# A change to a kernel

A Trainium2 kernel in raw Bass. Each change is traced through the code before it is run; then its result is given, and at the end why.

## The inputs

From the reference program:

~~~python
kernel_name = 'mk_xattn_ffn_d2_seqx_r4_9ff374'
~~~

The reference program's inputs, by name, type and shape:

~~~text
x: float32 [2, 512, 1024]
ctx_4096: float32 [2, 1024, 1024]
mask_BxSxS2_ff0: float32 [2, 512, 1024]
L0_xattn_x1_scale: float32 [1]
L0_xattn_x1_zp: float32 [1]
L0_xattn_x2_scale: float32 [1]
L0_xattn_x2_zp: float32 [1]
L0_ffn_W: float32 [1024, 1024]
L0_ffn_b: float32 [1024]
L0_ffn_A: float32 [8, 16, 1024]
L0_ffn_B: float32 [8, 1024, 16]
L0_ffn_router_W: float32 [8, 1024]
L0_ffn_router_b: float32 [8]
L1_xattn_wq: float32 [1024, 4096]
L1_xattn_wk: float32 [1024, 1024]
L1_xattn_wv: float32 [1024, 1024]
L1_xattn_wo: float32 [4096, 1024]
L1_ffn_W_up: float32 [1024, 1024]
L1_ffn_gate_w: float32 [4, 1024]
L1_ffn_expert_bias: float32 [4]
L1_ffn_lora_A: float32 [4, 8, 1024]
L1_ffn_lora_B: float32 [4, 1024, 8]
~~~

## The kernel

This version passes the check below. Parts that the changes do not touch are left out, as marked.

~~~python
from contextlib import ExitStack
import concourse.bass as bass
from concourse import mybir
F32 = mybir.dt.float32
F32R = mybir.dt.float32r
BF16 = mybir.dt.bfloat16
F16 = mybir.dt.float16
I32 = mybir.dt.int32
ALU = mybir.AluOpType
ACT = mybir.ActivationFunctionType
AX = mybir.AxisListType.X
MAGIC = 12582912.0
EPS = 1e-5
LOWEST = -3.4028234663852886e38
class Signal:
    def __init__(self, nc, ctx, name, order, step=1):
        self.sem = ctx.enter_context(nc.semaphore(name))
        self.step = step
        self.value = {key: (n + 1) * step for n, key in enumerate(order)}
        self.last = len(order) * step
    def __getitem__(self, key):
        return self.value[key]
def fl(ap):
    return ap.rearrange("p a b -> p (a b)")
def f32(ap):
    return ap.bitcast(F32)
def mm3(e, dst, lh, ll, rh, rl, start, stop):
    e.matmul(dst, ll, rh, start=start, stop=False)
    e.matmul(dst, lh, rl, start=False, stop=False)
    return e.matmul(dst, lh, rh, start=False, stop=stop)
def build(nc, A, out):
    with ExitStack() as ctx:
        build_in(nc, ctx, A, out)
RAW = (
    "w0:0 c0:1 c1:2 w1:0 c2:1 c3:2 c4:0 c5:1 c6:2 c7:0 w2:1 x0:2 w3:0 w4:1 x1:2 w5:0 x2:2 w6:1 x3:2 w7:0 x4:2 w8:1 "
    "x5:2 w9:0 x6:2 w10:1 x7:2 w11:0 w12:1 x8:2 w13:0 w14:1 x9:2 w15:0 w16:1 c8:2 w17:0 c9:1 c10:2 c11:1 c12:2 c13:0 "
    "c14:1 c15:2 w18:0 w19:1 x10:2 w20:0 w21:1 x11:2 w22:0 x12:2 w23:1 x13:2 w24:0 x14:2 w25:1 x15:2 w26:0 w27:1 "
    "w28:0 w29:1 w30:0 c16:2 w31:1 c17:0 c18:2 c19:1 c20:3 c21:0 c22:2 c23:1 w32:3 w33:0"
)
RAW_SLOT = {key: int(slot) for key, slot in (one.split(":") for one in RAW.split())}
RAW_ORDER = list(RAW_SLOT)
RAW_BEFORE = {}
for _slot in range(4):
    _in = [key for key in RAW_ORDER if RAW_SLOT[key] == _slot]
    RAW_BEFORE.update(zip(_in[1:], _in))
SPLIT_ORDER = (
    ["w0", "c0", "c1", "w1", "c2", "c3", "c4", "c5", "c6", "c7"] + [f"w{n}" for n in range(2, 17)]
    + ["c8", "c9", "c10", "w17", "c11", "c12", "c13", "c14", "c15"] + [f"w{n}" for n in range(18, 27)]
    + ["c16", "w27", "w28", "w29", "w30", "w31", "c17", "c18", "c19", "c20", "c21", "c22", "c23", "w32", "w33"]
)
LO_ON_POOL = [f"w{n}" for n in range(4, 32, 2) if n != 18]
LO_ON_DVE = [key for key in SPLIT_ORDER if key not in LO_ON_POOL]
KS = [s for s in range(64) if s // 2 % 2 == 1]
VS = [s for s in range(64) if s // 2 % 2 == 0]
KV_BANKS = [0, 1, 2, 3, 6]
WO_LAG = 14
TURN_BANKS = [5, 4, 6]
LNS = [(stage, i) for stage in "xfh" for i in range(8)] + [("y", i) for i in range(4, 8)]
LN_AT = {key: n for n, key in enumerate(LNS)}
TEMP = {("x", i): (0, 1, 2, 0)[i % 4] for i in range(8)}
TEMP.update({("f", i): (0, 1, 2, 0, 2, 0, 4, 3)[i] for i in range(8)})
TEMP.update({("h", i): (1, 2, 4, 3, 1, 2, 0, 1)[i] for i in range(8)})
TEMP.update({("r", 0): 1, ("r", 1): 0})
L0_TEMP = [1, 2, 1, 2, 1, 2, 1, 2]
L0_BANKS = [7, 4, 5]
FFN_BANKS = [[0, 1], [2, 6], [3, 4]] + [[0, 1], [2, 3]] * 2 + [[0, 1]]
W_ORDER = [("q", n) for n in range(9)]
for _p in range(1, 65):
    W_ORDER += [("q", 2 * _p + 7)] if _p < 61 else []
    W_ORDER += [("o", _p - 1, 0), ("o", _p - 1, 1)]
    W_ORDER += [("q", 2 * _p + 8)] if _p < 60 else []
W_AT = {key: n for n, key in enumerate(W_ORDER)}
W_SLOT = [n % 4 if n < 8 else n % 8 if n < 248 else 2 + (n - 248) % 6 for n in range(len(W_ORDER))]
W_BEFORE = {n: max([m for m in range(n) if W_SLOT[m] == W_SLOT[n]], default=None) for n in range(len(W_ORDER))}
H4_STATS_AT = {(40, 1): 0, (41, 1): 1, (42, 1): 2, (43, 1): 3}
H4_NORM_AT = {(46, 1): 0, (48, 1): 1, (50, 1): 2, (52, 1): 3}
# ... lines 77 to 84 stand in the diff
SQUARES = range(145)
H_SCALE = 1024.0
def build_in(nc, ctx, A, out):
    def alloc(stack, name, shape, dt=F32):
        return stack.enter_context(nc.sbuf_tensor(name, shape, dt))
    def signal(name, order, step=1):
        return Signal(nc, ctx, name, list(order), step)
    ps = ctx.enter_context(nc.psum_tensor("ps", [128, 8, 512], F32))
    k_d = nc.dram_tensor("k_scratch", [16, 128, 2, 1024], F16, kind="Internal").ap()
    v_d = nc.dram_tensor("v_scratch", [16, 128, 2, 1024], F16, kind="Internal").ap()
    h_d = nc.dram_tensor("h_scratch", [2, 128, 4, 2, 2, 512], F16, kind="Internal").ap()
    x2_d = nc.dram_tensor("x2_scratch", [8, 128, 1024], F32, kind="Internal").ap()
    x3_d = nc.dram_tensor("x3_scratch", [8, 128, 1024], F32, kind="Internal").ap()
    def bank(b):
        return ps[:, b, :]
    def pair(b):
        return fl(ps[:, b:b + 2, :])
    identf = alloc(ctx, "identf", [128, 128])
    sm = alloc(ctx, "sm", [128, 4, 20])
    scal = alloc(ctx, "scal", [128, 16])
    small = alloc(ctx, "small", [128, 176])
    vsc = alloc(ctx, "vsc", [128, 24])
    vso = alloc(ctx, "vso", [128, 16])
    twos = alloc(ctx, "twos", [128, 128])
    squares = alloc(ctx, "squares", [128, 146])
    sc = alloc(ctx, "sc", [128, 64])
    ksq = alloc(ctx, "ksq", [128, 26])
    kst = alloc(ctx, "kst", [128, 40])
    ksc = alloc(ctx, "ksc", [128, 16])
    more = ExitStack()
    araw2 = alloc(more, "araw2", [128, 4, 512])
    raw3b = alloc(more, "raw3b", [128, 1024])
    ag = alloc(more, "ag", [128, 8, 2, 36], F16)
    more.close()
    scan = alloc(ctx, "scan", [128, 7, 512])
    x_lo = alloc(ctx, "x_lo", [128, 4, 1024])
    one = ExitStack()
    raw = alloc(one, "raw", [128, 3, 1024])
    spare = alloc(one, "spare", [128, 2, 1024], F32R)
    x_hi = alloc(one, "x_hi", [128, 4, 1024])
    slots = alloc(one, "slots", [128, 8, 2, 1024], F32R)
    wh = alloc(one, "wh", [128, 2, 1024], F32R)
    wl = alloc(one, "wl", [128, 2, 1024], F32R)
    cosk = alloc(one, "cosk", [128, 1024])
    sink = alloc(one, "sink", [128, 1024])
    u_sb = alloc(one, "u_sb", [128, 2, 512])
    t_sb = alloc(one, "t_sb", [128, 512])
    staged = ExitStack()
    hst = alloc(staged, "hst", [128, 2, 2, 512], F16)
    staged.close()
    khl = alloc(one, "khl", [128, 2, 2, 512], F16)
    land = ExitStack()
    raw4 = alloc(land, "raw4", [128, 1024])
    land.close()
    junk = alloc(one, "junk", [128, 1024], BF16)
    alloc(one, "junk_pad", [128, 1024], F16)
# ... lines 141 to 157 left out
    two = ExitStack()
# ... lines 159 to 175 left out
    h4a = alloc(two, "h4a", [128, 1024])
# ... lines 177 to 183 left out
    h4p = alloc(two, "h4p", [128, 2048], F16)
# ... lines 185 to 191 left out
    raw3a = alloc(three, "raw3a", [128, 1024])
# ... lines 193 to 208 left out
    g_sb = alloc(three, "g_sb", [128, 2, 104])
    eb = alloc(three, "eb", [128, 8])
    three.close()
    def turned(H):
        return pT[:, 1 - H % 2, :, :]
    def h2(k, hl):
        return h2s[:, :, hl, k, :]
    def x_tile(i):
        return x_lo[:, i, :] if i < 4 else x_hi[:, i - 4, :]
    def slot(c, hl):
        s = c % 9
        if s == 6:
            return spare[:, hl, :]
        return slots[:, s if s < 6 else s - 1, hl, :]
    def sums():
        return ctab[:, 512:1024].bitcast(F16)
    def vhl(o, hl):
        return vhl_sb[:, o, hl, :]
    def temp(key):
        t = TEMP[key]
        return tmp[:, t, :] if t < 3 else (cosk if t == 3 else sink)[:, :]
    def split_dst(key, hl):
        n = int(key[1:])
        if key[0] == "c":
            return slot(n, hl)
        return (wl if hl else wh)[:, n % 2, :]
    def raw_at(key):
        return raw[:, RAW_SLOT[key], :] if RAW_SLOT[key] < 3 else raw4[:, :]
    def raw_src(key):
        n = int(key[1:])
        if key[0] == "x":
            return A["ctx"][n // 8, n % 8]
        if key[0] == "c":
            return A["ctxT"][n // 8, n % 8] if n < 16 else A["W"][n - 16]
        if n < 32:
            return A["wv" if n % 2 == 0 else "wk"][n % 16 // 2]
        return A["loraA"] if n == 32 else A["loraB"]
    def hT(k, hl):
        return (hTa if k < 4 else hTb if k < 6 else hTc)[:, :, hl, k % 4 if k < 6 else k - 6, :]
    def hT_part(w):
        return hTa[:, :, :, 2 * w:2 * w + 2, :] if w < 2 else (hTb if w == 2 else hTc)[:, :, :, :, :]
    def w_raw(n):
        r = W_SLOT[n]
        return araw[:, r, :] if r < 4 else araw2[:, r - 4, :]
    def w_dst(key, hl):
        if key[0] == "q":
            return (wql if hl else wqh)[:, key[1] % 6, :]
        return (wol if hl else woh)[:, key[1] % 4, key[2], :]
    def w_src(key):
        if key[0] == "q":
            return A["wq"][key[1] // 2 % 32, :, key[1] % 2 * 512:key[1] % 2 * 512 + 512]
        head = (2 * (key[1] // 2) + key[2]) % 32
        return A["wo"][head, :, key[1] % 2 * 512:key[1] % 2 * 512 + 512]
    def up(k, hl):
        if 0 < k < 4:
            return up_wq[:, k - 1, hl, :]
        return {0: up_hc[:, 1, hl, :], 4: up_hb[:, hl, :], 5: up_cs[:, hl, :], 6: up_ha[:, hl, :], 7: up_hc[:, 0, hl, :]}[k]
# ... lines 266 to 272 stand in the diff
        return h4t(i).rearrange("p a b -> p (a b)").bitcast(F32)
    def x3(i):
        return mask[:, i, :] if i < 4 else xa[:, i - 4, :]
    def h4(i):
        return h4a[:, :] if i < 4 else psb[:, i % 2, :]
    def h4_planes(i):
        return h4p[:, :] if i < 4 else pp[:, i % 2, :]
    def turn_bank(start):
        return TURN_BANKS[start % 3]
    def value_bank(H):
        return turn_bank(2 * H + 2) if H < 62 else (6, 4)[H - 62]
    def query_bank(H):
        return turn_bank(2 * H - 5) if H > 2 else 7 - H % 2
    def output_bank(m):
        return 0 if m > 241 and m % 2 else 7
    def steps():
        for s in range(64):
            if s % 32 == 0:
                yield [0 + s, 1 + s, 2 + s, 3 + s]
            elif s % 32 > 3:
                yield [s]
    def group_order(group):
        if len(group) == 1:
            return [(k, s) for k in range(8) for s in group]
        first, second = group[:2], group[2:]
        out = [(0, s) for s in first]
        for k in range(1, 8):
            out += [(k, s) for s in first] + [(k - 1, s) for s in second]
        return out + [(7, s) for s in second]
    def halves_done(s):
        return [s - 2, s - 1] if s % 4 == 2 else []
    X_NORM_AT = {0: 0, 8: 1, 12: 2, 16: 3, 25: 4, 36: 5, 40: 6, 44: 7}
    X_QUANTISE_AT = {6: 0, 10: 1, 14: 2, 18: 3, 26: 4, 38: 5, 42: 6, 46: 7}
    A_TURN_AT = {10: 0, 14: 1, 18: 2, 22: 3, 29: 4, 41: 5, 45: 6, 50: 7}
    C_LOAD_AT = {4: 1, 6: 2, 8: 3, 10: 4, 12: 5, 14: 6, 16: 7, 20: 8, 24: 9, 38: 11, 40: 12, 42: 13, 44: 14, 46: 15}
    C_QUANTISE_AT = {0: 0, 5: 1, 7: 2, 9: 3, 11: 4, 13: 5, 15: 6, 17: 7, 25: 8, 27: 9, 37: 10, 39: 11, 41: 12, 43: 13,
                     45: 14, 47: 15}
    L0_AT = {24: 0, 53: 1}
    SUM_AT = {21: 0, 51: 1}
    FFN_NORM_AT = {49: 0, 55: 1, 57: 2, 59: 3}
    FFN_TURN_AT = {56: 0, 58: 1}
    BIAS_AT = {56: 0, 57: 1, 60: 2, 61: 3}
    KEY_SUM_AT = {0: 0, 5: 1, 9: 2, 13: 3, 17: 4, 21: 5, 25: 6, 29: 7, 32: "c1"}
    quantised = []
    for n in range(64):
        if n in C_QUANTISE_AT:
            quantised.append(("x", C_QUANTISE_AT[n]))
        if n in X_QUANTISE_AT:
            quantised.append(("a", X_QUANTISE_AT[n]))
    h_tiles = [("h", i) for i in range(8)]
    heads = range(64)
    t_kv = signal("t_kv", [k for s in range(64) for k in ([(s, j) for j in range(7)] if s % 32 == 31 else []) + [s]])
    t_atr = signal("t_atr", range(8))
    t_l0 = signal("t_l0", [k for b in range(2) for k in [(b, "c", 0), (b, "c", 1)] + [(b, n) for n in range(8)]])
    t_htr = signal("t_htr", [("f", i) for i in range(8)] + h_tiles)
    t_kc = signal("t_kc", [*range(8), "c1"])
    t_rt = signal("t_rt", ["w", 0, 1, "v"])
# ... lines 330 to 332 left out
    t_q = signal("t_q", [(H, w) for H in range(64) for w in range(4)])
# ... lines 334 to 366 left out
    v_olo = signal("v_olo", heads)
    v_xa = signal("v_xa", range(256))
    v_h4 = signal("v_h4", range(8))
    v_us = signal("v_us", range(10))
    v_h4l = signal("v_h4l", range(8))
    v_g = signal("v_g", [(i, j) for i in range(8) for j in range(6)])
    v_z = signal("v_z", range(8))
    v_zl = signal("v_zl", range(8))
    v_y = signal("v_y", [(i, nh) for i in range(8) for nh in range(2)])
    v_lbz = signal("v_lbz", ["lbr"])
    v_zz = signal("v_zz", ["zs"])
    a_hi = signal("a_hi", SPLIT_ORDER)
    a_vh = signal("a_vh", VS)
    a_kq = signal("a_kq", [("c", c) for c in range(8)] + [*range(8)] + [("c", c) for c in range(8, 16)])
    a_khi = signal("a_khi", KS + [(i, j) for i in range(8) for j in range(2)])
    a_sqrt = signal("a_sqrt", [*range(24), "y", *range(24, 28)])
    a_rs = signal("a_rs", range(8))
    a_q = signal("a_q", range(16))
    a_a1T = signal("a_a1T", range(8))
    a_h2 = signal("a_h2", range(8))
    a_sq = signal("a_sq", [*SQUARES])
    a_rt = signal("a_rt", range(2))
    a_ts = signal("a_ts", range(2))
    a_whi = signal("a_whi", range(len(W_ORDER)))
    a_qhi = signal("a_qhi", heads)
    a_exp = signal("a_exp", range(256))
    a_ph = signal("a_ph", range(256))
    a_o = signal("a_o", heads)
    a_up = signal("a_up", range(8))
    a_ag = signal("a_ag", ["ag"])
    a_lb = signal("a_lb", ["lb"])
    a_h4 = signal("a_h4", range(8))
    a_g = signal("a_g", range(8))
    a_z = signal("a_z", range(8))
    p_lo = signal("p_lo", LO_ON_POOL)
    p_ku = signal("p_ku", KS)
    p_klo = signal("p_klo", KS)
    p_cs = signal("p_cs", [n for n in range(16) if n % 8])
    p_xb = signal("p_xb", range(8))
    p_wlo = signal("p_wlo", range(len(W_ORDER)))
    p_qu = signal("p_qu", heads)
    p_qlo = signal("p_qlo", heads)
    p_ws = signal("p_ws", range(len(W_ORDER)))
    p_up = signal("p_up", range(8))
    p_ag = signal("p_ag", ["ag"])
    p_lb = signal("p_lb", ["lb"])
    d_raw = [signal(f"d_raw{r}", [k for k in RAW_ORDER if RAW_SLOT[k] == r], 16) for r in range(4)]
    d_const = {n: signal(f"d_{n}", [n], 16) for n in ("scal", "bias", "ag", "lb", "eb")}
    d_unit = signal("d_unit", ["identf", "identb", "onesb"], 16)
    d_tab = signal("d_tab", ["cosk", "sink", "rw", "rb", "cosq", "sinq"], 16)
    d_x = [signal(f"d_x{i}", ["load", "store"] if i > 3 else ["load"], 16) for i in range(8)]
    d_khl = [signal(f"d_khl{o}", [s for s in KS if s % 2 == o] + [("h", i) for i in range(8)], 16)
             for o in range(2)]
    d_vhl = [signal(f"d_vhl{o}", [s for s in VS if s % 2 == o], 16) for o in range(2)]
    d_pt = [signal(f"d_pt{i}", heads, 16) for i in range(4)]
    d_h = [signal(f"d_h{w}", range(2), 16) for w in range(4)]
# ... lines 423 to 430 stand in the diff
    d_m = [signal(f"d_m{i}", [0, 1, "x3"], 16) for i in range(4)]
    d_xa = [signal(f"d_xa{i}", [1], 16) for i in range(4)]
    d_xs = [signal(f"d_xs{i}", [0], 16) for i in range(4)]
    d_h4 = [signal(f"d_h4{i}", ["x3", i, i + 4], 16) for i in range(4)]
    d_y = [[signal(f"d_y{sl}{nh}", [i for i in range(8) if i % 2 == sl], 16) for nh in range(2)] for sl in range(2)]
    def lo_done(e, key):
        if key[0] == "x":
            e.wait_ge(v_bq.sem, v_bq[key])
        elif key in LO_ON_DVE:
            e.wait_ge(v_lo.sem, v_lo[key])
        else:
            e.wait_ge(p_lo.sem, p_lo[key])
    def up_done(e, k):
        e.wait_ge(p_up.sem, p_up[k])
    def weights_split(e):
        e.wait_ge(p_lo.sem, p_lo.last)
        e.wait_ge(v_lo.sem, v_lo.last)
    def sync_program(e):
        def load_raw(key):
            if key in RAW_BEFORE:
                lo_done(e, RAW_BEFORE[key])
            r = RAW_SLOT[key]
            e.dma_start(raw_at(key), raw_src(key)).then_inc(d_raw[r].sem, 16)
        def load(name, dst):
            e.dma_start(dst, A[name]).then_inc(d_const[name].sem, 16)
        def store(s):
            o = s % 2
            dst = (k_d if s in KS else v_d)[s // 32 * 8 + s % 32 // 4, :, :, o * 512:o * 512 + 512]
            if s in KS:
                e.wait_ge(p_klo.sem, p_klo[s])
                e.dma_start(dst, khl[:, o, :, :]).then_inc(d_khl[o].sem, 16)
            else:
                e.wait_ge(v_klo.sem, v_klo[s])
                e.dma_start(dst, vhl_sb[:, o, :, :]).then_inc(d_vhl[o].sem, 16)
        for key in ("w0", "c0", "c1", "w1", "c2", "c3", "c4", "c5", "c6", "c7"):
            load_raw(key)
        e.dma_start(cosk[:, :], A["cosk"]).then_inc(d_tab.sem, 16)
        e.dma_start(sink[:, :], A["sink"]).then_inc(d_tab.sem, 16)
        load("scal", scal[:, 0:4])
        load_raw("w2")
        load_raw("x0")
        load_raw("w3")
        for i in range(4):
            e.dma_start(x_tile(i), A["x"][i]).then_inc(d_x[i].sem, 16)
        e.dma_start(identf[:, :], A["identf"]).then_inc(d_unit.sem, 16)
        e.dma_start(identb[:, :], A["identb"]).then_inc(d_unit.sem, 16)
        e.dma_start(onesb[:, :], A["onesb"]).then_inc(d_unit.sem, 16)
        def load_square(n):
            if n > 6:
                e.wait_ge(a_sq.sem, a_sq[n - 7])
            if n == 80:
                e.dma_start(scan[:, n % 7, 0:288], A["ag"]).then_inc(d_scan[n].sem, 16)
                return
            w, m = (A["wq"], n) if n < 64 else (A["up"], n - 64) if n < 80 else (A["wo"], n - 81)
            e.dma_start(scan[:, n % 7, :], w[m // 2, :, m % 2 * 512:m % 2 * 512 + 512]).then_inc(d_scan[n].sem, 16)
        for group in steps():
            s = group[0]
            n = s // 2
            if len(group) > 1:
# ... lines 490 to 497 left out
                if s == 0:
                    for i in range(4, 8):
                        e.dma_start(x_tile(i), A["x"][i]).then_inc(d_x[i].sem, 16)
# ... lines 501 to 516 left out
            if s == 62:
                load_raw("c19")
                e.wait_ge(a_kq.sem, a_kq.last)
                load_raw("c20")
            if s == 55:
                e.wait_ge(v_l0.sem, v_l0[1, 7, 1])
                e.dma_start(ctab[:, :], A["bias"]).then_inc(d_const["bias"].sem, 16)
                e.dma_start(small[:, 64:128], A["rw"]).then_inc(d_tab.sem, 16)
                e.dma_start(small[:, 40:56], A["rb"]).then_inc(d_tab.sem, 16)
# ... lines 526 to 529 left out
            if s - 1 in KS:
                store(s - 1)
            if s in C_LOAD_AT:
                load_raw(f"x{C_LOAD_AT[s]}")
            for m in range(81):
                if SQUARE_LOAD_STEP[m] == s:
                    load_square(m)
        load_raw("c21")
        store(63)
        for key in ("c22", "c23", "w32", "w33"):
            load_raw(key)
        def store_x2(i):
            e.wait_ge(v_x2.sem, v_x2[i, 1])
            e.dma_start(x2_d[i], x_tile(i)).then_inc(d_x[i].sem, 16)
        def store_h(tile):
            b, i = tile // 4, tile % 4
            for j in range(2):
                e.wait_ge(v_klo.sem, v_klo[tile, j])
                e.dma_start(h_d[b, :, i, j, :, :], hst[:, j, :, :]).then_inc(d_khl[j].sem, 16)
        def load_w(key):
            n = W_AT[key]
            if W_BEFORE[n] is not None:
                e.wait_ge(p_wlo.sem, p_wlo[W_BEFORE[n]])
            elif n > 7:
                e.wait_ge(a_sq.sem, a_sq.last)
            e.dma_start(w_raw(n), w_src(key)).then_inc(d_ar[W_SLOT[n]].sem, 16)
        def load_h(b, w):
            e.wait_ge(d_khl[w // 2].sem, d_khl[w // 2]["h", 4 * b + 3])
            e.dma_start(hT_part(w), h_d[b, :, :, w // 2, :, w % 2 * 256:w % 2 * 256 + 256].rearrange(
                "p i l (k t) -> p i l k t", k=2)).then_inc(d_h[w].sem, 16)
        def load_k(G):
            if G < 16:
                if G > 1:
                    e.wait_ge(t_s.sem, t_s[16 * (G - 2) + 15])
                e.dma_start(ksb[:, G % 2, :, :], k_d[G]).then_inc(d_k[G % 2].sem, 16)
        def load_v(G):
            if G < 16:
                if G > 1:
                    e.wait_ge(t_av.sem, t_av[4 * (G - 2) + 3])
                e.dma_start_transpose(vsb[:, G % 2, :, :], v_d[G].rearrange("p a b -> p (a b)")).then_inc(d_v[G % 2].sem, 16)
        def turn_p(n):
            H, i = n // 4, n % 4
            e.wait_ge(v_pl.sem, v_pl[n])
            if H > 1:
                e.wait_ge(t_av.sem, t_av[H - 2])
            e.dma_start_transpose(turned(H)[:, :, i * 128:i * 128 + 128], pp[:, n % 3, :]).then_inc(d_pt[i].sem, 16)
        def load_mask(b, i):
            e.dma_start(mask[:, i, :], A["mask"][b * 4 + i]).then_inc(d_m[i].sem, 16)
        def load_x3(i):
            e.wait_ge(d_xs[i].sem, d_xs[i][0])
            e.dma_start(x3_first(i), x3_d[i]).then_inc(d_h4[i].sem, 16)
        def load_x3_again(i):
            e.dma_start(mask[:, i, :], x3_d[i]).then_inc(d_m[i].sem, 16)
        def turn_h4(i):
            e.wait_ge(v_h4l.sem, v_h4l[i])
            if i > 3:
# ... lines 586 to 598 stand in the diff
        weights_split(e)
        for n in range(4):
            load_w(("q", n))
        for n in range(88, 130):
            load_square(n)
        for i in range(4):
            store_h(i)
            for n in (range(130, 136), range(136, 141), range(141, 145), [])[i]:
                load_square(n)
            if i == 1:
                store_x2(4)
                store_x2(5)
        e.wait_ge(t_lt.sem, t_lt[1])
        e.wait_ge(t_fm.sem, t_fm[5, 1])
        load_h(0, 0)
        load_h(0, 1)
        store_h(4)
        e.wait_ge(v_h.sem, v_h["h", 5])
        for i in (4, 5):
            e.wait_ge(d_x[i].sem, d_x[i]["store"])
        load_h(0, 2)
        e.wait_ge(t_htr.sem, t_htr["h", 3])
        load_h(0, 3)
        store_h(5)
        for n in range(4, 6):
            load_w(("q", n))
        e.dma_start(cosq[:, :], A["cosq"]).then_inc(d_tab.sem, 16)
        e.dma_start(sinq[:, :], A["sinq"]).then_inc(d_tab.sem, 16)
        store_x2(6)
        e.wait_ge(t_fl.sem, t_fl.last)
        for o in range(2):
            e.wait_ge(d_khl[o].sem, d_khl[o][62 + o])
            e.wait_ge(d_vhl[o].sem, d_vhl[o].last)
        load_k(0)
        for i in range(3):
            load_mask(0, i)
        store_h(6)
        load_w(("q", 6))
        load_mask(0, 3)
        load_v(0)
        store_x2(7)
        store_h(7)
        load_w(("q", 7))
        e.wait_ge(t_htr.sem, t_htr.last)
        turn_p(0)
        for p in range(68):
            if p % 4 == 0:
                load_k(p // 4 + 1)
            for w in range(4):
                t = 4 * p + w
                if (p, w) == (0, 3):
                    for o in range(2):
                        e.wait_ge(d_khl[o].sem, d_khl[o].last)
                if t + 1 < 256:
                    turn_p(t + 1)
                if t == 0:
# ... lines 655 to 657 left out
                elif w == 0 and p < 60:
                    load_w(("q", 2 * p + 9))
                elif w == 3 and p < 59:
# ... lines 661 to 663 left out
                if 115 <= t < 119:
                    e.wait_ge(t_q.sem, t_q[31, t - 115])
                    load_h(1, t - 115)
                if (p, w) in UP_LOAD_AT:
                    load_up(UP_LOAD_AT[p, w])
# ... lines 669 to 688 left out
            if p == 63:
                e.wait_ge(v_max.sem, v_max.last)
                for i in range(4):
                    load_x3_again(i)
            if p == 64:
                e.wait_ge(t_av.sem, t_av.last)
# ... lines 695 to 702 left out
        for sl in range(2):
            for nh in range(2):
                e.wait_ge(d_y[sl][nh].sem, d_y[sl][nh].last)
    def tensor_program(e):
# ... lines 707 to 727 left out
        def key_squares(key):
            if key == 0:
                e.wait_ge(v_scal.sem, v_scal[0])
            elif key == "c1":
# ... lines 732 to 745 left out
        def a_turn(tile):
# ... lines 747 to 749 left out
            if tile == 0:
                e.wait_ge(d_unit.sem, d_unit.last)
# ... lines 752 to 759 left out
        def sum_product(b):
            e.wait_ge(p_cs.sem, p_cs[8 * b + 7])
            e.wait_ge(v_kc.sem, v_kc["c1" if b else 4, 0])
            if b == 0:
                e.wait_ge(d_unit.sem, d_unit.last)
# ... lines 765 to 769 left out
        def l0_product(b):
            e.wait_ge(a_a1T.sem, a_a1T[4 * b + 3])
            e.wait_ge(v_bq.sem, v_bq[f"x{8 * b + 7}"])
            for n in range(8):
# ... lines 774 to 776 left out
                elif n:
# ... lines 778 to 788 left out
        def square_sums(what):
            if what == "w":
                e.wait_ge(v_scal.sem, v_scal[0])
                e.wait_ge(a_sq.sem, a_sq[63])
                e.wait_ge(v_l0.sem, v_l0[1, 6, 0])
                e.matmul(ps[:, 7, 0:64], twos[:, :], squares[:, 0:64], start=True, stop=True).then_inc(t_rt.sem, 1)
            else:
                e.wait_ge(a_sq.sem, a_sq.last)
# ... lines 797 to 800 left out
        def ffn_turn(tile):
            if 0 < tile < 4 or tile > 4:
                e.wait_ge(v_h2.sem, v_h2[tile - 1])
            elif tile == 0:
                e.wait_ge(d_unit.sem, d_unit.last)
# ... lines 806 to 858 left out
        def ffn_half(tile, nh):
            if (tile, nh) == (2, 0):
                e.wait_ge(v_kr.sem, v_kr[63])
            elif (tile, nh) == (2, 1):
# ... lines 863 to 929 left out
        def q_part(H, w):
            if w % 2 == 0:
                n = W_AT["q", 2 * H + w // 2]
                e.wait_ge(p_wlo.sem, p_wlo[n])
# ... lines 934 to 937 left out
            elif w == 0 and H == 4:
                e.wait_ge(v_klo.sem, v_klo[7, 1])
            elif w == 0 and H == 3:
                e.wait_ge(v_klo.sem, v_klo[7, 1])
            elif w == 0 and H == 2:
# ... lines 943 to 947 left out
            m.then_inc(t_q.sem, 1)
# ... lines 949 to 980 left out
        def wo_part(m):
            j, nh, i = m // 8, m // 4 % 2, m % 4
            if i == 0:
                e.wait_ge(p_wlo.sem, p_wlo[W_AT["o", m // 4, 1]])
# ... lines 985 to 988 left out
            elif m == 243:
# ... lines 990 to 997 left out
        def gate(i):
            e.wait_ge(d_h4[i % 4].sem, d_h4[i % 4][i])
            if i == 0:
                e.wait_ge(p_ag.sem, p_ag["ag"])
                e.wait_ge(v_olo.sem, v_olo.last)
            else:
                e.wait_ge(v_g.sem, v_g[i - 1, 0])
            if i == 2:
                e.wait_ge(v_xa.sem, v_xa.last)
# ... lines 1007 to 1012 left out
        def main3(i, k, nh, bk):
            if i == 0 and nh == 0:
                up_done(e, k)
            if k == 0 and nh == 0:
                e.wait_ge(d_h4[i % 4].sem, d_h4[i % 4][i])
            if k == 0:
                if (i, nh) == (0, 0):
                    e.wait_ge(v_olo.sem, v_olo[59])
                elif (i, nh) == (2, 0):
                    e.wait_ge(v_xa.sem, v_xa.last)
                elif i > 1:
                    e.wait_ge(v_y.sem, v_y[i - 2, nh])
                elif i == 0:
                    e.wait_ge(v_max.sem, v_max[254])
                else:
                    e.wait_ge(v_max.sem, v_max.last)
            mm3(e, bank(bk), h4t(i)[:, k, :], h4t(i)[:, 8 + k, :], up(k, 0)[:, nh * 512:nh * 512 + 512],
                up(k, 1)[:, nh * 512:nh * 512 + 512], k == 0, False)
        def z_turn(i):
# ... lines 1032 to 1034 left out
            else:
                e.wait_ge(v_olo.sem, v_olo.last)
# ... lines 1037 to 1103 left out
    def vector_program(e):
# ... lines 1105 to 1142 left out
        def layernorm(key, x, dst):
# ... lines 1144 to 1160 left out
            elif key[0] in "hy":
# ... lines 1162 to 1360 left out
        def last_scales(j):
# ... lines 1362 to 1365 left out
            elif j == 1:
                half_exponents(u[:, 6:9], u[:, 3:6]).then_inc(v_us.sem, 1)
            elif j == 2:
                e.tensor_scalar(u[:, 9:12], u[:, 6:9], 2.0 ** 63, None, ALU.mult).then_inc(v_us.sem, 1)
            elif j == 3:
# ... lines 1371 to 1397 left out
        for group in steps():
# ... lines 1399 to 1419 left out
            elif s == 30:
# ... lines 1421 to 1423 left out
            elif s == 31:
# ... lines 1425 to 1427 left out
            elif s == 63:
                kv_end(s)
            elif s == 62:
# ... lines 1431 to 1505 left out
        def q_end(H):
            e.wait_ge(t_q.sem, t_q[H, 3])
            if H == 0:
                e.wait_ge(d_tab.sem, d_tab["sinq"])
                e.wait_ge(t_fl.sem, t_fl.last)
# ... lines 1511 to 1550 left out
        def first_stats(i):
            c = sm[:, i, :]
            x = x3_first(i)
            e.wait_ge(d_h4[i].sem, d_h4[i]["x3"])
# ... lines 1555 to 1581 left out
        def h4_lo(i):
            e.wait_ge(a_h4.sem, a_h4[i])
            p = h4_planes(i)
            tt(p[:, 1024:2048], h4(i), p[:, 0:1024], ALU.subtract).then_inc(v_h4l.sem, 1)
# ... lines 1586 to 1626 left out
        for p in range(68):
# ... lines 1628 to 1660 left out
            if p == 64:
                e.wait_ge(t_av.sem, t_av.last)
# ... lines 1663 to 1682 left out
    def scalar_program(e):
# ... lines 1684 to 1694 left out
        def kv_end(s):
# ... lines 1696 to 1701 left out
            elif o == 1:
# ... lines 1703 to 1732 left out
        def ffn_hi(tile):
            bk, i = 4 if tile < 4 else 6, tile % 4
            e.wait_ge(t_htr.sem, t_htr["f", tile])
            if tile == 0:
                e.wait_ge(t_l0.sem, t_l0.last)
            elif tile > 3:
# ... lines 1739 to 1744 left out
        def lora_hi(b):
# ... lines 1746 to 1748 left out
            else:
                for o in range(2):
                    e.wait_ge(d_vhl[o].sem, d_vhl[o].last)
# ... lines 1752 to 1757 left out
        def square(n):
            e.wait_ge(d_scan[n].sem, d_scan[n]["s", n])
            if n == 80:
                both = scan[:, n % 7, 0:288].rearrange("p (k m) -> p k m", k=8)
                e.activation(both[:, :, 0:32], both[:, :, 0:32], ACT.Square, accum_out=squares[:, 80:81])
                e.activation(both[:, :, 32:36], both[:, :, 32:36], ACT.Square, accum_out=squares[:, 81:82]).then_inc(a_sq.sem, 1)
                return
            at = n if n < 80 else n + 1
            e.activation(scan[:, n % 7, :], scan[:, n % 7, :], ACT.Square, accum_out=squares[:, at:at + 1]).then_inc(a_sq.sem, 1)
# ... lines 1767 to 1778 left out
        for group in steps():
# ... lines 1780 to 1792 left out
            elif s == 30:
                split_hi("c9")
                split_hi("c10")
            elif s == 62:
                split_hi("c17")
                split_hi("c18")
            elif s == 31:
# ... lines 1800 to 1803 left out
            elif s == 63:
                split_hi("c19")
            elif s % 2 and s < 61:
# ... lines 1807 to 1845 left out
        def split_w(key):
            n = W_AT[key]
            e.wait_ge(p_ws.sem, p_ws[n])
            if key[0] == "q":
                if key[1] == 0:
                    weights_split(e)
                if key[1] > 5:
                    m = key[1] - 6
                    e.wait_ge(t_q.sem, t_q[m // 2, 1 if m % 2 == 0 else 3])
            elif key[1] > 3:
# ... lines 1856 to 1883 left out
        for n in range(123, 126):
            square(n)
        lora_hi(1)
        root(("h", 2))
        h_hi(1)
        for n in range(126, 135):
            square(n)
        root(("h", 3))
        h_hi(2)
        for n in range(135, 140):
            square(n)
        root(("h", 4))
        h_hi(3)
        for n in range(140, 145):
            square(n)
        root(("h", 5))
        h_hi(4)
        root(("h", 6))
        h_hi(5)
        root(("h", 7))
        split_w(("q", 3))
        split_w(("q", 4))
        h_hi(6)
        e.activation(small[:, 24:25], scal[:, 10:11], ACT.Exp)
        def q_hi(H):
            e.wait_ge(p_qu.sem, p_qu[H])
            if H > 1:
                e.wait_ge(t_s.sem, t_s[4 * H - 5])
            e.copy(qsb[:, H % 2, 0, :], ua[:, :]).then_inc(a_qhi.sem, 1)
        def exp(n):
            H, i = n // 4, n % 4
            P = psb[:, n % 3, :]
            c = st[:, H % 4, :]
            e.wait_ge(v_max.sem, v_max[n])
            e.activation(P, P, ACT.Exp, bias=c[:, i:i + 1], scale=-1.0, accum_out=c[:, 8 + i:9 + i]).then_inc(a_exp.sem, 1)
        def p_hi(n):
            i, r = n % 4, n % 3
            e.wait_ge(v_rs.sem, v_rs[n, 1])
            if n > 2:
                e.wait_ge(d_pt[(n - 3) % 4].sem, d_pt[(n - 3) % 4][(n - 3) // 4])
            e.activation(pp[:, r, 0:1024], psb[:, r, :], ACT.Copy, scale=st[:, n // 4 % 4, 16 + i:17 + i]).then_inc(a_ph.sem, 1)
        def o_hi(H):
            e.wait_ge(t_av.sem, t_av[H])
            if H > 3:
                e.wait_ge(t_wo.sem, t_wo[8 * (H // 2 - 2) + 7])
            e.activation(osb[:, H % 4, 0, :], bank(value_bank(H)), ACT.Copy, scale=vso[:, H // 4:H // 4 + 1]).then_inc(a_o.sem, 1)
        def first_roots():
            e.wait_ge(v_ln.sem, v_ln["y", 3, 2])
            e.activation(sm[:, :, 15:16].rearrange("p i c -> p (i c)"), sm[:, :, 14:15].rearrange("p i c -> p (i c)"),
                         ACT.Sqrt).then_inc(a_sqrt.sem, 1)
        def h4_hi(i):
            e.wait_ge(v_h4.sem, v_h4[i])
            if i in (4, 5):
                e.wait_ge(d_pt[7 - 2 * (i % 2) - 4].sem, d_pt[7 - 2 * (i % 2) - 4].last)
            elif i:
                before = i - 1 if i < 4 else i - 2
# ... lines 1940 to 1949 stand in the diff
        def split_ag():
            e.wait_ge(d_const["ag"].sem, 16)
            e.wait_ge(v_us.sem, v_us.last)
            of = ag_raw[:, :].rearrange("p (k m) -> p k m", k=8)
            for a, z in ((0, 32), (32, 36)):
                scale = squares[:, 17 + a // 32:18 + a // 32]
                e.activation(ag[:, :, 0, a:z], of[:, :, a:z], ACT.Copy, scale=scale)
                m = e.activation(of[:, :, a:z], of[:, :, a:z], ACT.Copy, scale=scale)
            m.then_inc(a_ag.sem, 1)
        def gate_copy(i):
            e.wait_ge(t_g.sem, t_g[i])
            if i > 1:
                e.wait_ge(v_z.sem, v_z[i - 2])
            e.copy(g_sb[:, i % 2, 68:104], ps[:, gate_bank(i), 36:72]).then_inc(a_g.sem, 1)
        q_hi(0)
        h_hi(7)
        exp(0)
        q_hi(1)
        p_hi(0)
        split_w(("q", 5))
        exp(1)
        p_hi(1)
        exp(2)
        splits = iter(W_ORDER[6:])
        for p in range(66):
            for w in range(4):
                n = 4 * p + w
                if 2 <= p < 64 and w == 0:
                    o_hi(p - 2)
                if p == 64 and w == 0:
                    o_hi(63)
                if p < 62 and w == 3:
                    q_hi(p + 2)
                if n + 2 < 256:
                    p_hi(n + 2)
                if (p == 0 and w != 2) or 1 <= p <= 59 or (p == 60 and w < 3) or (61 <= p <= 63 and w < 2):
                    split_w(next(splits))
                if n + 3 < 256:
                    exp(n + 3)
                if (p, w) == (45, 1):
                    first_roots()
                if (p, w) in H4_HIGH_AT:
                    h4_hi(H4_HIGH_AT[p, w])
                if (p, w) == (54, 1):
                    split_ag()
                if (p, w) in UP_AT:
                    up_hi(UP_AT[p, w])
                if p == 65 and w in (1, 3):
                    gate_copy(w // 2)
            if p == 63:
                o_hi(62)
                split_w(next(splits))
                split_w(next(splits))
                e.wait_ge(d_const["lb"].sem, 16)
                e.wait_ge(t_av.sem, t_av[59])
                e.activation(lbs[:, :], lbr[:, :], ACT.Copy, scale=squares[:, 22:23])
# ... lines 2006 to 2017 left out
    def gpsimd_program(e):
# ... lines 2019 to 2048 left out
                if C_QUANTISE_AT.get(s, 0) % 8:
                    sum_up(C_QUANTISE_AT[s])
                if s in BIAS_AT:
                    bias(BIAS_AT[s])
        bias(4)
        bias(5)
        def scale_w(n):
            if n < len(W_ORDER):
                wo, r = W_ORDER[n][0] == "o", W_SLOT[n]
                e.wait_ge(d_ar[r].sem, d_ar[r][n])
                if n == 0:
                    e.wait_ge(v_ws.sem, v_ws["w", 9])
                if wo and n < 12:
                    e.wait_ge(v_ws.sem, v_ws["v", 8])
                G = W_ORDER[n][1] // 8 % 8
                scale = sc[:, 17:18] if wo else kst[:, 30 + G:31 + G]
                e.tensor_scalar(w_raw(n), w_raw(n), scale, None, ALU.mult).then_inc(p_ws.sem, 1)
        def low_w(n):
            key = W_ORDER[n]
            e.wait_ge(a_whi.sem, a_whi[n])
            e.tensor_tensor(w_dst(key, 1), w_raw(n), w_dst(key, 0), ALU.subtract).then_inc(p_wlo.sem, 1)
        def split_w(key):
            scale_w(W_AT[key] + 1)
            low_w(W_AT[key])
        def q_lo(H):
            e.wait_ge(v_qr.sem, v_qr[H])
            e.tensor_tensor(ua[:, :], ua[:, :], ta[:, :], ALU.add).then_inc(p_qu.sem, 1)
            e.wait_ge(a_qhi.sem, a_qhi[H])
            e.tensor_tensor(qsb[:, H % 2, 1, :], ua[:, :], qsb[:, H % 2, 0, :], ALU.subtract).then_inc(p_qlo.sem, 1)
        bias(6)
        scale_w(0)
        bias(7)
        for n in range(4):
            split_w(("q", n))
        q_lo(0)
        split_w(("q", 4))
        q_lo(1)
        low_w(5)
        scale_w(6)
        splits = iter(W_ORDER[6:])
        for p in range(66):
            for w in range(4):
                if (p == 0 and w != 2) or 1 <= p <= 59 or (p == 60 and w < 3) or (61 <= p <= 63 and w < 2):
                    split_w(next(splits))
                if (p, w) in UP_AT:
                    k = UP_AT[p, w]
                    e.wait_ge(a_up.sem, a_up[k])
                    e.tensor_tensor(up(k, 1), raw3(k), up(k, 0), ALU.subtract).then_inc(p_up.sem, 1)
                if p < 62 and w == 2:
                    q_lo(p + 2)
            if p == 63:
                split_w(next(splits))
                split_w(next(splits))
            if p == 56:
                e.wait_ge(a_ag.sem, a_ag["ag"])
                e.tensor_tensor(ag[:, :, 1, :], ag_raw[:, :].rearrange("p (k m) -> p k m", k=8), ag[:, :, 0, :],
# ... lines 2105 to 2111 stand in the diff
    block.tensor(tensor_program)
    block.vector(vector_program)
    block.scalar(scalar_program)
    block.gpsimd(gpsimd_program)
def kernel(**inp):
    import ml_dtypes
    import numpy as np
    import concourse.bacc as bacc
    from concourse.bass_utils import run_bass_kernel_spmd as run
    def c(a):
        return np.ascontiguousarray(a)
    f = {k: np.asarray(v) for k, v in inp.items()}
    ctx = f["ctx_4096"]
    def slices(w, n):
        return c(w.reshape(8, 128, n, 128).transpose(2, 1, 0, 3).reshape(n, 128, 1024))
    def rows(w, m):
        return c(w.reshape(8, 128, m).transpose(1, 0, 2).reshape(128, 8 * m))
    inv = (np.float32(1.0) / (np.float64(10000.0) ** (np.arange(0, 128, 2, dtype=np.float32) / np.float32(128)))
           .astype(np.float32)).astype(np.float32)
    ang = (np.arange(1024, dtype=np.float32)[None, :] * inv[:, None]).astype(np.float32)
    cos, sin = np.cos(ang.astype(np.float64)), np.sin(ang.astype(np.float64))
    root = float(np.sqrt(np.float32(128.0)))
    cosk = np.concatenate([cos, cos], 0).astype(np.float32)
    sink = np.concatenate([sin, -sin], 0).astype(np.float32)
    cosq = (np.concatenate([cos, cos], 0)[:, :512] / root * 2.0 ** -12).astype(np.float32)
    sinq = (np.concatenate([sin, -sin], 0)[:, :512] / root * 2.0 ** -12).astype(np.float32)
    scal = np.concatenate([f[n].reshape(1) for n in
                           ("L0_xattn_x1_scale", "L0_xattn_x1_zp", "L0_xattn_x2_scale", "L0_xattn_x2_zp")])
    onehot = np.zeros((128, 8), np.float32)
    onehot[np.arange(128), np.arange(128) // 16] = 1
    rb = np.concatenate([np.tile(f["L0_ffn_router_b"][None, :], (128, 1)), onehot], 1)
    eb = np.concatenate([np.tile(f["L1_ffn_expert_bias"][None, :], (128, 1)), np.ones((128, 4), np.float32)], 1)
    arrays = {
        "identf": np.eye(128, dtype=np.float32),
        "identb": np.eye(128).astype(ml_dtypes.bfloat16),
        "onesb": np.ones((128, 128), np.float16),
        "x": f["x"].reshape(8, 128, 1024),
        "ctx": ctx.reshape(2, 8, 128, 1024),
        "ctxT": ctx.transpose(0, 2, 1).reshape(2, 8, 128, 1024),
        "mask": f["mask_BxSxS2_ff0"].reshape(8, 128, 1024),
        "scal": np.tile(scal[None, :], (128, 1)),
        "cosk": cosk, "sink": sink, "cosq": cosq, "sinq": sinq,
        "wk": slices(f["L1_xattn_wk"], 8), "wv": slices(f["L1_xattn_wv"], 8), "wq": slices(f["L1_xattn_wq"], 32),
        "wo": f["L1_xattn_wo"].reshape(32, 128, 1024),
        "W": f["L0_ffn_W"].T.reshape(8, 128, 1024),
        "bias": np.tile(f["L0_ffn_b"][None, :], (128, 1)),
        "loraA": rows(f["L0_ffn_A"].reshape(128, 1024).T, 128),
        "loraB": f["L0_ffn_B"].transpose(0, 2, 1).reshape(128, 1024),
        "rw": rows(f["L0_ffn_router_W"].T, 8),
        "rb": rb, "eb": eb,
        "up": f["L1_ffn_W_up"].T.reshape(8, 128, 1024),
        "ag": rows(np.concatenate([f["L1_ffn_lora_A"].reshape(32, 1024).T, f["L1_ffn_gate_w"].T], 1), 36),
        "lb": np.tile(f["L1_ffn_lora_B"].transpose(0, 2, 1).reshape(32, 1024), (3, 1)),
    }
    nc = bacc.Bacc("TRN2", target_bir_lowering=False, num_devices=1, dynamic_dma_scratch_size=256)
    arrays = {"in_" + k: c(v) for k, v in arrays.items()}
# ... lines 2168 to 2173 left out
~~~

## The check

Each version is built for the chip and then run in the instruction-level simulator with its race detector on. The run must end, and the outputs must be finite and agree with the reference within bounds. A version can fail by a data race, a semaphore race, a deadlock, NaN or inf, wrong values, a read of memory that it has not written, or a refusal by the build. The simulator fills memory that was never written with NaN and refuses most reads of bytes that still belong to an earlier tile.

## Change 1, to the kernel above

~~~diff
--- before.py
+++ after.py
@@ -77,8 +77,8 @@
 H4_HIGH_AT = {(46, 2): 0, (48, 2): 1, (50, 2): 2, (52, 2): 3}
 H4_LOW_AT = {(46, 3): 0, (48, 3): 1, (50, 3): 2, (52, 3): 3}
 H4_TURN_AT = {(47, 1): 0, (49, 1): 1, (51, 1): 2, (53, 1): 3}
-UP_AT = {(60, 3): 0, (61, 3): 1, (62, 0): 2, (62, 1): 3, (62, 3): 4, (63, 0): 5, (63, 2): 6, (64, 0): 7}
-UP_LOAD_AT = {(59, 0): 0, (60, 3): 1, (61, 2): 2, (62, 1): 3, (62, 2): 4, (62, 3): 5, (63, 1): 6, (63, 3): 7}
+UP_AT = {(59, 3): 0, (61, 2): 1, (61, 3): 2, (62, 1): 3, (62, 2): 4, (63, 0): 5, (63, 1): 6, (63, 3): 7}
+UP_LOAD_AT = {(58, 0): 0, (58, 1): 1, (58, 2): 2, (60, 3): 3, (61, 0): 4, (62, 0): 5, (62, 2): 6, (62, 3): 7}
 SQUARE_STEPS = sorted([*range(8, 18), 38] + [19, 20, 21, 23, 24] * 3 + [25, 26] + [*range(48, 60)] * 3
                       + [27, 28, 39, 40, 42, 43, 44, 46] * 2 + [29])
 SQUARE_LOAD_STEP = [max(SQUARE_STEPS[n - 7] + 1 if n > 6 else 0, SQUARE_STEPS[n] - 2) for n in range(81)]
@@ -266,7 +266,7 @@
     def gate_bank(i):
         return 4 if i < 2 else 7
     def raw3(k):
-        return (raw3b, raw3a)[k % 2][:, :]
+        return (raw3b[:, :], h4a[:, :], h4p[:, :].bitcast(F32), raw3a[:, :])[k % 4]
     def h4t(i):
         return h4t01[:, i % 4, :, :] if i % 4 < 2 else (h4t2, h4t3)[i % 4 - 2][:, :, :]
     def x3_first(i):
@@ -423,8 +423,8 @@
     SCANNED = [[("s", n) for n in range(81) if n % 7 == r] + [("s", n) for n in range(81, 145) if n % 7 == r - 4]
                for r in range(8)]
     d_ar = [signal(f"d_ar{r}", SCANNED[r] + [n for n in range(len(W_ORDER)) if W_SLOT[n] == r], 16) for r in range(8)]
-    d_r3 = [signal(f"d_r3{r}", [("s", n) for n in range(81, 145) if n % 7 == 4 + r] + [k for k in range(8) if k % 2 == r], 16)
-            for r in range(3)]
+    d_r3 = [signal(f"d_r3{r}", [("s", n) for n in range(81, 145) if n % 7 == 4 + r] + [k for k in range(8) if k % 4 == r], 16)
+            for r in range(4)]
     d_scan = {n: d_ar[n % 7] if n < 81 else d_ar[4 + n % 7] if n % 7 < 4 else d_r3[n % 7 - 4] for n in SQUARES}
     d_k = [signal(f"d_k{r}", [G for G in range(16) if G % 2 == r], 16) for r in range(2)]
     d_v = [signal(f"d_v{r}", [G for G in range(16) if G % 2 == r], 16) for r in range(2)]
@@ -586,13 +586,17 @@
                 e.wait_ge(t_l3.sem, t_l3[i - 4, 1])
             e.dma_start_transpose(h4t(i), h4_planes(i)).then_inc(d_h4[i % 4].sem, 16)
         def load_up(k):
-            if k > 1:
-                up_done(e, k - 2)
+            if k > 3:
+                up_done(e, k - 4)
+            elif k == 0:
+                e.wait_ge(a_sq.sem, a_sq.last)
             elif k == 1:
+                e.wait_ge(v_h4l.sem, v_h4l[3])
+            elif k == 2:
+                e.wait_ge(d_h4[3].sem, d_h4[3][3])
+            else:
                 e.wait_ge(p_wlo.sem, p_wlo[W_AT["q", 127]])
-            else:
-                e.wait_ge(a_sq.sem, a_sq.last)
-            e.dma_start(raw3(k), A["up"][k]).then_inc(d_r3[k % 2].sem, 16)
+            e.dma_start(raw3(k), A["up"][k]).then_inc(d_r3[k % 4].sem, 16)
         for n in range(81, 88):
             load_square(n)
         e.wait_ge(t_kv.sem, t_kv[63])
@@ -1940,10 +1944,12 @@
                 e.wait_ge(d_h4[before % 4].sem, d_h4[before % 4][before])
             e.copy(h4_planes(i)[:, 0:1024], h4(i)).then_inc(a_h4.sem, 1)
         def up_hi(k):
-            e.wait_ge(d_r3[k % 2].sem, d_r3[k % 2][k])
+            e.wait_ge(d_r3[k % 4].sem, d_r3[k % 4][k])
             e.wait_ge(v_us.sem, v_us.last)
-            if k:
+            if k == 5:
                 e.wait_ge(v_qr.sem, v_qr.last)
+            elif k:
+                e.wait_ge(t_q.sem, t_q.last)
             scale = squares[:, 16:17]
             e.activation(up(k, 0), raw3(k), ACT.Copy, scale=scale)
             e.activation(raw3(k), raw3(k), ACT.Copy, scale=scale).then_inc(a_up.sem, 1)
@@ -2105,7 +2111,7 @@
                                 ALU.subtract).then_inc(p_ag.sem, 1)
             if p == 64:
                 e.wait_ge(a_lb.sem, a_lb["lb"])
-                e.wait_ge(p_up.sem, p_up.last)
+                e.wait_ge(p_wlo.sem, p_wlo.last)
                 e.tensor_tensor(lbs[64:96, :], lbr[64:96, :], f32(lbs[64:96, :]), ALU.subtract).then_inc(p_lb.sem, 1)
     block = ctx.enter_context(nc.Block())
     block.sync(sync_program)
~~~

### Trace

1. Hunks in order.
- UP_AT and UP_LOAD_AT get new positions for the eight splits and loads of the "up" weights.
- `raw3(k)` becomes a ring of four: raw3b, h4a, h4p seen as F32, raw3a.
- `d_r3` gets a fourth signal, keyed by `k % 4`.
- `load_up` gets new waits, and its increment goes to `d_r3[k % 4]`.
- `up_hi` waits on `d_r3[k % 4]`, on `v_qr.last` only for k=5, and on `t_q.last` for the other k above 0.
- Pool's wait before the `lbs` subtract changes from `p_up.last` to `p_wlo.last`.

2. Shapes. h4a is [128,1024] F32, 4096 bytes. h4p is [128,2048] F16, also 4096 bytes, so `.bitcast(F32)` gives [128,1024], equal to `A["up"][k]`. raw3a and raw3b are as before. All four are SBUF, so ScalarE, Pool and DMA may touch them. No new tensor is allocated, only one semaphore is added.

3. Semaphore keys. `d_r3[0..2]` hold the squares with n%7 = 4, 5, 6, then k=(0,4), (1,5), (2,6). `d_r3[3]` has no square (n%7 is never 7) and holds k=3,7 at 16 and 32. `d_scan` indexes only 0..2. Can a square's increment be mixed with that of an up load? `load_up(0)` waits `a_sq.last`, and ScalarE waited for each scan, so all those increments are in before k=0, and k=1,2 follow on the same queue. Loads k and k+4 are parted by `up_done(e, k - 4)`. Full multiples of 16 are waited for, as the Trainium skill's DMA page asks.

4. Load k=0, raw3b. The `more` stack lies over `scan`: araw2 takes 8192 bytes, raw3b bytes 8192 to 12287, which are scan slots 4 and 5. The last user is a square, and `a_sq.last` closes it.

5. Load k=1 at (58,1), h4a. Its printed users are h4(i) for i<4: `h4_hi` reads it, then `h4_lo` reads it in `tt(p[:, 1024:2048], h4(i), p[:, 0:1024], ...)`, which increments v_h4l. `h4_lo` waits a_h4 first, so `v_h4l[3]` covers both readers. Tiles 4 to 7 use psb instead. H4_LOW_AT puts tile 3 at (52,3), well before 58.

6. Load k=2 at (58,2), h4p. The last reader is the transpose `e.dma_start_transpose(h4t(i), h4_planes(i))` for i=3, issued at (53,1). Does the wait mean that transpose? `d_h4[3]` has order ["x3", 3, 7], so `[3]` is 32, and the full 32 needs both. Tile 7 would be 48, and its planes are in pp. Completion, not issue, is waited for.

7. Load k=3 at (60,3), raw3a. W_ORDER has 9 + 59*4 = 245 entries before ("q",127), so that is n=245. Pool consumes entries 6 to 8 at p=0 and four per p up to 59, reaching 244; n=245 is at (60,0). The wait is the one that the old k=1 load into raw3a had, at the same position. k=7 reuses raw3a after p_up[3].

8. Reuse. load 4 at (61,0) needs p_up[0], Pool (59,3). load 5 at (62,0) needs p_up[1], Pool (61,2). load 6 at (62,2) needs p_up[2], Pool (61,3). load 7 at (62,3) needs p_up[3], Pool (62,1). p_up follows a_up, and a_up is on ScalarE's in-place write, so all readers are finished at each reload.

9. Is there a cycle? SP stalls at (62,0) until ScalarE reaches (61,2). SP has by then issued `turn_p(249)`, since it precedes `load_up` in the body. That transpose needs v_pl[249], hence p_hi(249) at ScalarE (61,3). ScalarE at (61,2) needs t_q[63,3], but by program order it has already issued p_hi(248) and exp(249). Vector's score 250 needs p_hi(247) and p_hi(248), both given. `q_hi(62)` was at (60,3) and `o_hi(59)` at (61,0), so tensor has its inputs for the work up to q_part(63,3) as far as printed. The exact tensor loop is left out. The old code waited for the later v_qr.last at (61,3), one step on. No printed wait closes a cycle.

10. SP at (62,3) waits for Pool (62,1), and Pool there needs scale_w(252). The old load 5 at (62,3) also waited for Pool's (62,1), with the same splits before it, so the weight loads needed are the same ones. The other distances are equal or looser. ScalarE's p_hi(251) at (62,1) needs d_pt for 248, issued by SP at (61,3). It holds.

11. Load order against use: up_hi(0..7) at (59,3), (61,2), (61,3), (62,1), (62,2), (63,0), (63,1), (63,3) each follow their load in SP's order, and ScalarE and Pool share UP_AT, so their orders match.

12. Is `t_q.last` enough for the destinations? k=1..3 go to up_wq. Three entries of 4096 bytes match wqh plus wql (2 * 6 * 512 F16 = 12288 bytes), read by the query matmuls; Pool's last write there was waited on by tensor via p_wlo. k=4, 6, 7 bear the names of hTb, hTa and hTc, also query matmul operands. k=5, up_cs, fits cosq and sinq, which Vector reads, and it keeps `v_qr.last`. The alias lines are left out, so this rests on names and sizes.

13. k=0, up_hc[:,1], had no t_q wait before and has none now, but moves from (60,3) to (59,3). In the old place tensor's q(63) was likewise not waited for, so this half cannot be hT bytes in use. Might it be over h4p or something freed in p=60? The lines are left out; nothing printed shows it.

14. Pool's `lbs` wait. In the old order the Pool instruction just before was up 7 at (64,0). Now up 7 is at (63,3), and two split_w follow after the w loop at p=63, ending in low_w(255), which is p_wlo.last. The Trainium skill says consecutive Pool instructions are not a barrier between cores; core k works on its own 16 partitions. The subtract reads lbr and lbs of partitions 64 to 95, written by DMA and ScalarE and covered by a_lb. The ScalarE lbs write at p=63 now follows up_hi(7), so it meets no pending split. Tensor takes each up plane through `up_done(e, k)` and does not lean on p_lb for it in the printed lines.

15. Weighing. Ring, counts, reload waits and positions agree. The riskiest new access is the DMA into h4p, closed by `e.wait_ge(d_h4[3].sem, d_h4[3][3])`; next is k=0's earlier write, whose alias is unseen. The forecast is that it passes, with the remaining doubt on a data race or a stall.

Verdict before the run: it passes the check (chance of passing: 77 in 100).

### Result

The version passed the check.

## Why change 1 passed

A near version failed with a data race:

~~~text
RaceCondition: Serialization hazard (Pool instruction with Q7 core 4 reading SBUF partitions 64-79 then Pool instruction with Q7 core 0 reading SBUF partitions 64-79): the earlier instruction is Pool instruction #753 and engine Pool is only synchronized with Pool instructions through #751 when the current instruction issues; two Q7 cores both reading, or both writing, the same 16 SBUF partitions at the same time can corrupt data and hang the Pool engine (seen on trn2 hardware). Make the Pool engine wait for the earlier instruction's completion before it issues the current one.
Earlier instruction:
[cut]
~~~

From that version to this one:

~~~diff
--- before.py
+++ after.py
@@ -2112,5 +2112,5 @@
             if p == 64:
                 e.wait_ge(a_lb.sem, a_lb["lb"])
-                e.wait_ge(p_up.sem, p_up.last)
+                e.wait_ge(p_wlo.sem, p_wlo.last)
                 e.tensor_tensor(lbs[64:96, :], lbr[64:96, :], f32(lbs[64:96, :]), ALU.subtract).then_inc(p_lb.sem, 1)
     block = ctx.enter_context(nc.Block())
~~~

Pool's last subtract works on `lbs[64:96, :]`. Q7 cores are counted from the operand's start partition (a settled fact), so core 0 reads partitions 64-79 there. In a Pool instruction on all 128 partitions core 4 reads them. By the message, two cores must not both read the same 16 partitions at once. The Trainium skill's GPSIMD page adds that consecutive Pool instructions are no barrier between cores.

The moved `UP_AT` puts up 7 at (63, 3). After the w loop of p=63 come two `split_w`: `scale_w(255)`, `low_w(254)`, `low_w(255)`; `scale_w(256)` emits nothing, because W_ORDER has 256 entries. The near version's `e.wait_ge(p_up.sem, p_up.last)` covers Pool's instructions only through up 7, and `a_lb` reaches `scale_w(255)` through ScalarE's split. That fits "synchronized ... through #751", so #753 is likely `low_w(255)`. `e.wait_ge(p_wlo.sem, p_wlo.last)` waits for that last instruction.

In the kernel before the change, up 7 stood at (64, 0), after every split, so `p_up.last` was enough.

On a chip. No chip run of this version is shown, and a pass in the simulator leaves that open.

The trace in hindsight. The forecast was right, but the reasons missed the deciding hazard. Step 14 found the Pool order, ending in `low_w(255)`, yet argued only about written data and never said what the new wait prevents. Its "core k works on its own 16 partitions" is false for this operand: it starts at 64, so core 0 takes 64-79, which core 4 reads in full-height instructions. Its remark that the ScalarE `lbs` write "meets no pending split" does not hold for Pool's half of the weight splits: by then ScalarE has waited for `p_ws[255]`, and no printed wait covers `low_w(254)` and `low_w(255)`, so `a_lb` does not cover them. Step 15 therefore ranked the wrong access riskiest; the Pool read of partitions 64-79 is the one shown to fail. The other numbers recount correctly: 245 entries before ("q",127), 32 for `d_h4[3][3]`, `scale_w(252)`. Steps 9, 12 and 13 rested on left-out lines; the pass settles their stall and alias doubts for the simulator only.

To carry over. When a change reorders Pool instructions ahead of one whose operand starts at a partition other than 0, check that a wait or an explicit drain covers the last earlier Pool instruction in which another Q7 core also reads, or also writes, those partitions, even if both only read.
